# A change to a kernel

A Trainium2 kernel in Tile for eight cores. Each change is traced through the code before it is run; then its result is given, and at the end why.

## The inputs

From the reference program:

~~~python
kernel_name = 'mk_macaron_d1_jaxref_r4_8cde1e'
~~~

The reference program's inputs, by name, type and shape, before any split over the cores:

~~~text
L0_attn_x: bfloat16 [2, 2048, 256]
L0_attn_in_proj_w: bfloat16 [1024, 256]
L0_attn_conv_w: bfloat16 [512, 4]
L0_attn_conv_b: bfloat16 [512]
L0_attn_x_proj_w: bfloat16 [96, 512]
L0_attn_dt_proj_w: bfloat16 [512, 64]
L0_attn_dt_proj_b: bfloat16 [512]
L0_attn_A_log: bfloat16 [512, 16]
L0_attn_D: bfloat16 [512]
L0_attn_out_proj_w: bfloat16 [256, 512]
L0_attn_c_fc_w: bfloat16 [512, 256]
L0_attn_c_proj_w: bfloat16 [256, 512]
L0_ffn_gate_w: bfloat16 [8, 256]
L0_ffn_gate_b: bfloat16 [8]
L0_ffn_W1: bfloat16 [8, 256, 1024]
L0_ffn_b1: bfloat16 [8, 1024]
L0_ffn_W2: bfloat16 [8, 1024, 256]
L0_ffn_b2: bfloat16 [8, 256]
~~~

## The kernel

This version passes the check below. Parts that the changes do not touch are left out, as marked.

~~~python
from contextlib import ExitStack, contextmanager
import concourse.bass as bass
import concourse.tile as tile
from concourse import mybir
from concourse.kernels.custom_comms.mesh import (
    tile_mesh_allgather_device,
    tile_mesh_alltoall_device,
    tile_mesh_reducescatter_device,
)
BF = mybir.dt.bfloat16
F32 = mybir.dt.float32
U32 = mybir.dt.uint32
# ... lines 13 to 22 left out
RMS_EPS = 1.1920928955078125e-07
# ... lines 24 to 37 left out
class K:
    def __init__(self, tc, ins, outs, es):
        self.tc, self.nc, self.ins, self.out = tc, tc.nc, ins, outs[0]
        self.cst = es.enter_context(tc.sbuf_pool(name="cst", bufs=1))
        self.keep = es.enter_context(tc.sbuf_pool(name="keep", bufs=1))
        self.st = es.enter_context(tc.sbuf_pool(name="st", bufs=3))
        self.dr = es.enter_context(tc.tile_pool(name="dr", bufs=1, space=bass.MemoryType.DRAM))
        self.pa = es.enter_context(tc.psum_pool(name="pa", bufs=4))
        self.pb = es.enter_context(tc.psum_pool(name="pb", bufs=4))
# ... lines 47 to 49 left out
    def ps(self, shape, dt=F32, pool=None):
        self.nt += 1
        if pool is None:
            return self.pa.tile(shape, dt, name=f"psa{self.nt}", tag="a")
        return pool.tile(shape, dt, name=f"psb{self.nt}", tag="b")
    def setup(self):
        nc, ins, c = self.nc, self.ins, self.cst
        self.pid = nc.partition_id()
        self.b4 = (self.pid // 4) * 4
# ... lines 59 to 61 left out
        for h in range(2):
            first.append(nc.sync.dma_start(out=self.xin[:, 2 * h:2 * h + 2, :],
                                           in_=ins["L0_attn_x"][0, bass.ds(self.q * 256 + h * 1024, 256), :]
                                           .rearrange("(k p) d -> p k d", p=128)))
        gw = c.tile([8, 256], BF, name="gw")
        nc.scalar.dma_start(out=gw[:], in_=ins["L0_ffn_gate_w"][:, :])
        self.gb = c.tile([128, 8], BF, name="gb")
        nc.scalar.dma_start(out=self.gb[:], in_=ins["L0_ffn_gate_b"][:].unsqueeze(0).to_broadcast([128, 8]))
        b1b = c.tile([8, 128], BF, name="b1b")
        nc.scalar.dma_start(out=b1b[:], in_=ins["L0_ffn_b1"][0].rearrange("(k p) -> k p", p=128))
        self.b2 = c.tile([128, 256], BF, name="b2")
        nc.scalar.dma_start(out=self.b2[:], in_=ins["L0_ffn_b2"][:, :].to_broadcast([128, 256]))
        self.W1 = c.tile([128, 2, 1024], BF, name="W1")
        d = nc.sync.dma_start(out=self.W1[:], in_=ins["L0_ffn_W1"][0].rearrange("(k p) f -> p k f", p=128))
# ... lines 76 to 78 left out
        d = nc.sync.dma_start(out=self.W2[:], in_=ins["L0_ffn_W2"][0].rearrange("(k p) d -> p k d", p=128))
# ... lines 80 to 97 left out
        self.idb = c.tile([128, 128], BF, name="idb")
        nc.vector.tensor_copy(self.idb[:], self.idf[:])
# ... lines 100 to 111 left out
        nc.vector.tensor_copy(self.ecol[:], self.iof[:, bass.ds(self.pid, 1)])
        p = self.ps([128, 3, 8], BF)
        for k in range(2):
            nc.tensor.transpose(p[:, k, :], gw[:, k * 128:(k + 1) * 128], self.idb[0:8, 0:8])
        nc.tensor.transpose(p[:, 2, :], b1b[:], self.idb[0:8, 0:8])
        self.gwT = {F32: c.tile([128, 3, 8], F32, name="gwT"), BF: c.tile([128, 3, 8], BF, name="gwTb")}
        nc.scalar.copy(self.gwT[BF][:], p[:])
        nc.scalar.copy(self.gwT[F32][:], p[:])
# ... lines 120 to 123 left out
        self.ngs = c.tile([128, 8], F32, name="ngs")
        nc.scalar.activation(self.ngs[:], p[:], AF.Copy, scale=-1.0)
# ... lines 126 to 130 left out
    def tr(self, dst, srcs, ev):
# ... lines 132 to 135 left out
        for i, s in enumerate(srcs):
            nc.tensor.transpose(p[:, i, :], s, self.idb[0:w, 0:w])
        if ev == "v":
            nc.vector.tensor_copy(dst, p[:])
        else:
            nc.scalar.copy(dst, p[:])
    def warm(self, n):
        p = self.ps([128, 512], pool=self.pb)
        for i in range(n):
            self.nc.tensor.matmul(p[:], self.idb[:], self.zero[:, 0:512], start=(i == 0), stop=(i == n - 1))
    def load_mamba(self):
        nc, ins = self.nc, self.ins
        ld = nc.sync
        self.w_win = win = self.stg.tile([128, 8, 256], BF, name="win")
        d = ld.dma_start(out=win[:], in_=ins["L0_attn_in_proj_w"].rearrange("(k p) d -> p k d", p=128))
# ... lines 151 to 153 left out
        with nc.allow_non_contiguous_dma("small vectors"):
            ld.dma_start(out=small[:, :, 0:4], in_=ins["L0_attn_conv_w"].rearrange("(k p) c -> p k c", p=128))
            ld.dma_start(out=small[:, :, 4:5], in_=ins["L0_attn_conv_b"].rearrange("(k p o) -> p k o", p=128, o=1))
            ld.dma_start(out=own[:, 0:16], in_=ins["L0_attn_A_log"][:, :])
            ld.dma_start(out=own[:, 16:17], in_=ins["L0_attn_dt_proj_b"][:].unsqueeze(1))
            ld.dma_start(out=own[:, 17:18], in_=ins["L0_attn_D"][:].unsqueeze(1))
        self.w_xpw = xpw = self.stg.tile([96, 512], BF, name="xpw")
        ld.dma_start(out=xpw[:], in_=ins["L0_attn_x_proj_w"][:, :])
        self.w_dtw = dtw = self.stg.tile([128, 64], BF, name="dtw")
        ld.dma_start(out=dtw[:], in_=ins["L0_attn_dt_proj_w"][:, :])
        self.w_wo = wo = self.stg.tile([128, 2, 512], BF, name="wo")
        ld.dma_start(out=wo[:], in_=ins["L0_attn_out_proj_w"].rearrange("(k p) e -> p k e", p=128))
    def load_mlp(self, gate):
        nc, ins = self.nc, self.ins
        ld = nc.sync
        self.w_cf = cf = self.stg.tile([128, 4, 256], BF, name="cf")
        a = ld.dma_start(out=cf[:], in_=ins["L0_attn_c_fc_w"].rearrange("(k p) d -> p k d", p=128))
        self.w_cp = cp = self.stg.tile([128, 2, 512], BF, name="cp")
        b = ld.dma_start(out=cp[:], in_=ins["L0_attn_c_proj_w"].rearrange("(k p) e -> p k e", p=128))
        self.after(a, gate)
        self.after(b, gate)
    def setup_mamba(self):
# ... lines 176 to 189 left out
        for m in range(4):
            nc.tensor.transpose(p[:, m, :], xpw[:, m * 128:(m + 1) * 128], self.idb[0:96, 0:96])
        for lo, hi, to in ((0, 64, 0), (80, 96, 64), (64, 80, 80)):
            nc.scalar.copy(self.xpT[:, :, to:to + hi - lo], p[:, :, lo:hi])
        self.dtT = c.tile([64, 1, 128], BF, name="dtT")
        self.tr(self.dtT[:], [dtw[:]], "s")
        self.woT = c.tile([128, 4, 256], BF, name="woT")
        self.cfT = c.tile([128, 2, 512], BF, name="cfT")
        self.cpT = c.tile([128, 4, 256], BF, name="cpT")
        self.tr(self.woT[:].rearrange("p j (a b) -> p (j a) b", a=2),
                [wo[:, k, j * 128:(j + 1) * 128] for j in range(4) for k in range(2)], "v")
        self.tr(self.cpT[:].rearrange("p j (a b) -> p (j a) b", a=2),
                [cp[:, k, j * 128:(j + 1) * 128] for j in range(4) for k in range(2)], "s")
        self.tr(self.cfT[:].rearrange("p k (a b) -> p (k a) b", a=4),
                [cf[:, j, k * 128:(k + 1) * 128] for k in range(2) for j in range(4)], "v")
    def scale_small(self):
        nc, c = self.nc, self.cst
        small = self.w_small
        self.sm = c.tile([128, 4, 5], F32, name="sm")
        self.in_order(nc.gpsimd.tensor_copy(self.sm[:], small[:]), self.sent)
        self.wk4 = {}
    def scale_own(self, last):
        nc, c = self.nc, self.cst
# ... lines 213 to 218 stand in the diff
        self.idD = c.tile([128, 128], BF, name="idD")
        nc.gpsimd.tensor_scalar(self.idD[:], self.idb[:], so[:, 17:18], None, ALU.mult)
    def scale_taps(self, m, last=None):
        nc, win = self.nc, self.w_win
        w = self.stg.tile([128, 4, 256], BF, name=f"wk4_{m}")
        for k in range(4):
            if m == 0:
                self.in_order(nc.gpsimd.tensor_scalar(w[:, k, :], win[:, m, :], self.sm[:, m, k:k + 1], None, ALU.mult),
                              last)
            else:
                nc.scalar.activation(w[:, k, :], win[:, m, :], AF.Copy, scale=self.sm[:, m, k:k + 1])
        self.wk4[m] = w
    def setup_taps(self):
        self.WkT = self.cst.tile([128, 4, 4, 2, 128], BF, name="WkT")
        for m in range(4):
            self.tr(self.WkT[:, m].rearrange("p a b c -> p (a b) c"),
                    [self.wk4[m][:, k, h * 128:(h + 1) * 128] for k in range(4) for h in range(2)],
                    "s" if m % 2 else "v")
    def after(self, inst, *others):
        for o in others:
            self.tc.add_manual_dep(
                inst.ins, o.ins.name,
                mybir.DependencyInfo(mybir.DependencyClass.Sync, mybir.DependencyReason.DATA),
                reason="start order")
    def in_order(self, inst, *others):
        for o in others:
            self.tc.add_manual_dep(
                inst.ins, o.ins.name,
                mybir.DependencyInfo(mybir.DependencyClass.NoSync, mybir.DependencyReason.SCHED_ONLY),
                reason="issue order")
# ... lines 249 to 254 left out
    def stats(self, x, name):
        nc = self.nc
        n = x.shape[1]
        st = self.st.tile([128, n, 6], F32, name=f"{name}_st", tag=f"bnst{n}")
        mv = self.st.tile([128, n, 2], F32, name=f"{name}_mv", tag=f"bnmv{n}")
        for k in range(n):
            nc.vector.bn_stats(st[:, k, :], x[:, k, :])
        for k in range(n):
            nc.vector.bn_aggr(mv[:, k, :], st[:, k, :])
        return mv
    def rsqrt(self, out, v):
        nc = self.nc
        nc.scalar.activation(out, v, AF.Ln)
        nc.scalar.activation(out, out, AF.Exp, scale=-0.5)
    @contextmanager
    def scope(self, name, **pools):
        old = {k: getattr(self, k, None) for k in pools}
        with ExitStack() as es:
            for k, n in pools.items():
                setattr(self, k, es.enter_context(self.tc.sbuf_pool(name=f"{name}_{k}", bufs=n, reuse_waits="tile")))
# ... lines 275 to 277 left out
    def route_logits(self, li, h, x):
# ... lines 279 to 281 left out
        for t in range(2):
            p = self.ps([128, 2, 128], dt)
            for k in range(2):
                nc.tensor.transpose(p[:, k, :], x[:, 2 * h + t, k * 128:(k + 1) * 128],
                                    self.idb[:] if li == 0 else self.idf[:])
            nc.scalar.copy(xT[:, t], p[:])
        return xT
    def route_mm(self, li, xT):
        nc = self.nc
        dt = BF if li == 0 else F32
        lp = self.ps([128, 2, 8])
        for t in range(2):
            for k in range(2):
                nc.tensor.matmul(lp[:, t, :], xT[:, t, k, :], self.gwT[dt][:, k, :],
                                 start=(k == 0), stop=(k == 1))
        return lp
    def route_stats(self, li, h, x):
        nc = self.nc
# ... lines 300 to 314 stand in the diff
            eng.tensor_scalar(xnb[:, k, :], x[:, 2 * h + k, :], mv[:, k, 0:1], rs[:, k, :],
                              ALU.subtract, ALU.mult)
        return xnb, [lambda k=k: step(k) for k in range(2)]
    def route_pick(self, li, h, lp, rs, gs, fill=()):
        nc, st = self.nc, self.st
        fill = list(fill)
        lg = st.tile([128, 2, 8], F32, name=f"lg{li}{h}", tag="lg")
        for t in range(2):
            nc.vector.scalar_tensor_tensor(lg[:, t, :], lp[:, t, :], rs[:, t, :], gs[:, t, :], ALU.mult, ALU.add)
        srt = st.tile([128, 2, 8], F32, name=f"srt{li}{h}", tag="srt")
        idx = st.tile([128, 2, 8], U32, name=f"idx{li}{h}", tag="idx")
        for t in range(2):
            nc.vector.max(srt[:, t, :], lg[:, t, :])
        if fill:
            fill.pop(0)()
        for t in range(2):
            nc.vector.max_index(idx[:, t, :], srt[:, t, :], lg[:, t, :])
        ex = st.tile([128, 2, 8], F32, name=f"ex{li}{h}", tag="ex")
        nc.vector.tensor_tensor(ex[:], srt[:], srt[:, :, 0:1].to_broadcast([128, 2, 8]), ALU.subtract)
        nc.scalar.activation(ex[:], ex[:], AF.Exp)
        ri = self.keep.tile([128, 2, 2], F32, name=f"si{li}{h}", tag=f"si{h}")
        nc.vector.tensor_copy(ri[:], idx[:, :, 0:2])
        if fill:
            fill.pop(0)()
        z = st.tile([128, 2, 1], F32, name=f"z{li}{h}", tag="z")
        nc.vector.reduce_sum(z[:], ex[:], axis=AX.X)
        nc.vector.reciprocal(z[:], z[:])
        rp = self.keep.tile([128, 2, 2], F32, name=f"sp{li}{h}", tag=f"sp{h}")
        nc.vector.tensor_tensor(rp[:], ex[:, :, 0:2], z[:].to_broadcast([128, 2, 2]), ALU.mult)
        return ri, rp
    def route_send(self, li, items):
        tc, xd = self.tc, self.xd[li]
        sends = [(self.ri[li][:, h], r[0][:].rearrange("p k c -> p (k c)"), "R p c -> S p R c") for h, r, _ in items]
        sends += [(self.rp[li][:, h], r[1][:].rearrange("p k c -> p (k c)"), "R p c -> S p R c") for h, r, _ in items]
        sends += [(xd[h * 2048:(h + 1) * 2048, :], xnb[:], "R p k d -> S (R k p) d") for h, _, xnb in items]
        n = len(sends)
        with tc.collective(replica_groups=G8, shared_outs=[o for o, _, _ in sends], sems=n) as cc:
            inc = [cc.remote_dma_broadcast_einops(o, i, remote_sem=cc.sems[j], repeat=r)
                   for j, (o, i, r) in enumerate(sends)]
            self.sent = cc.last_trigger
            for j in range(n):
                cc.wait_inc(cc.sems[j], inc[j], acquire=[sends[j][0]])
    def expert_rows(self, li):
        nc, tc, wk, rot = self.nc, self.tc, self.ewk, self.erot
# ... lines 359 to 375 left out
        self.warm(6)
        inc = small("inc")
        for c in range(2):
            blocks = ct[:, 0, c * 32:(c + 1) * 32]
            nc.vector.tensor_tensor_scan(inc[:, c, :], self.ones[:, 0:32], blocks, float(c * CAP), ALU.mult, ALU.add)
        pos = small("pos")
        nc.vector.tensor_tensor(pos[:].rearrange("p c g -> p (c g)"), ct[:, 1, :],
                                inc[:].rearrange("p c g -> p (c g)"), ALU.add)
        keep = small("kept")
        for c in range(2):
            nc.vector.scalar_tensor_tensor(keep[:, c, :], pos[:, c, :], float((c + 1) * CAP), M[:, c, :],
                                           ALU.is_le, ALU.mult)
        pr = small("pr")
        for c in range(2):
            nc.gpsimd.tensor_tensor(by_token(pr[:, c, :]), rpv[:, :, :, :, c], by_token(keep[:, c, :]), ALU.mult)
        prob = small("prob", two=False)
        nc.gpsimd.tensor_tensor(prob[:], pr[:, 0, :], pr[:, 1, :], ALU.add)
        sl = small("sl")
        nc.vector.tensor_tensor(sl[:], pos[:], keep[:], ALU.mult)
        slot = small("slot", I16, two=False)
        nc.vector.scalar_tensor_tensor(slot[:], sl[:, 0, :], -1.0, sl[:, 1, :], ALU.add, ALU.add)
# ... lines 397 to 401 left out
        ohi = nc.vector.tensor_tensor(oh[:], hi[:].unsqueeze(2).to_broadcast([128, 32, NH]),
                                      self.h128[:].unsqueeze(1).to_broadcast([128, 32, NH]), ALU.is_equal)
        R = wk.tile([128, 32, 3, NH], BF, name=f"R{li}", tag="R")
        for j in range(2):
            sj = slice(16 * j, 16 * j + 16)
            nc.scalar.activation(R[:, sj, 0, :], oh[:, sj], AF.Copy, scale=self.iop[:])
            nc.gpsimd.tensor_tensor(R[:, sj, 1, :], oh[:, sj], self.blk[:, sj].unsqueeze(2).to_broadcast([128, 16, NH]),
                                    ALU.mult)
            nc.gpsimd.tensor_tensor(R[:, sj, 2, :], oh[:, sj], prob[:, sj].unsqueeze(2).to_broadcast([128, 16, NH]),
                                    ALU.mult)
        if li == 0:
            for m in (2, 3):
                self.scale_taps(m)
        inv = self.ps([128, 3, NH])
        for j in range(4):
            ohl = wk.tile([128, 128, 8], BF, name=f"ohl{li}{j}", tag=f"ohl{j}")
            nc.vector.tensor_tensor(ohl[:], lo[:, j * 8:(j + 1) * 8].unsqueeze(1).to_broadcast([128, 128, 8]),
                                    lon[:], ALU.is_equal)
            for g in range(8):
                nc.tensor.matmul(inv[:].rearrange("p a b -> p (a b)"), ohl[:, :, g],
# ... lines 422 to 428 stand in the diff
        nc.vector.scalar_tensor_tensor(tokf[:], sv[:, 1, :], 128.0, sv[:, 0, :], ALU.mult, ALU.add)
        gi = wk.tile([128, NH], U32, name=f"gi{li}", tag="gi")
        nc.vector.tensor_scalar(gi[:], tokf[:], -128.0, 0.0, ALU.add, ALU.max)
        emp = wk.tile([128, NH], F32, name=f"emp{li}", tag="emp")
        nc.vector.tensor_scalar(emp[:], tokf[:], 128.0, 16384.0, ALU.is_lt, ALU.mult)
        si = wk.tile([128, NH], U32, name=f"si{li}", tag="si")
        nc.vector.scalar_tensor_tensor(si[:], tokf[:], -128.0, emp[:], ALU.add, ALU.max)
        xg = wk.tile([128, NH, 256], BF, name=f"xg{li}", tag="xg")
        ga = [nc.gpsimd.indirect_dma_start(out=xg[:, h, :], out_offset=None, in_=xd[:, :],
                                           in_offset=bass.IndirectOffsetOnAxis(ap=gi[:, h:h + 1], axis=0))
              for h in range(NH)]
        if li == 0:
            self.zero_part(0, *ga)
            self.setup_mamba()
            self.scale_own(ga[-1])
            self.scale_taps(0, ga[-1])
        part = self.part[li]
        self.scat = []
        def turn(ch):
            XT = rot.tile([128, 2, 256], BF, name=f"XT{li}_{ch}", tag="XT")
            p = self.ps([128, 2, 2, 128], BF)
            for s in range(2):
                for k in range(2):
                    nc.tensor.transpose(p[:, k, s, :], xg[:, ch * 2 + s, k * 128:(k + 1) * 128], self.idb[:])
            nc.vector.tensor_copy(XT[:], p[:].rearrange("p k s c -> p k (s c)"))
            return XT
        def hidden(ch, XT):
            hm = rot.tile([128, 8, 256], BF, name=f"hm{li}_{ch}", tag="hm")
            for f in range(8):
# ... lines 458 to 461 left out
                if f % 2 == 0:
                    nc.scalar.activation(hm[:, f, :], p[:], AF.Relu, bias=self.b1[:, f:f + 1])
                else:
                    nc.vector.tensor_scalar(hm[:, f, :], p[:], self.b1[:, f:f + 1], 0.0, ALU.add, ALU.max)
            return hm
        def rows(ch, hm):
            for s in range(2):
                h = ch * 2 + s
                pb2 = rot.tile([128, 256], BF, name=f"pb2{li}_{h}", tag="pb2")
                nc.scalar.activation(pb2[:], self.b2[:], AF.Copy, scale=sv[:, 2, h:h + 1])
# ... lines 472 to 476 left out
                nc.vector.scalar_tensor_tensor(yb[:], p[:], sv[:, 2, h:h + 1], pb2[:], ALU.mult, ALU.add)
                sc = nc.gpsimd.indirect_dma_start(out=part[:, :],
                                                  out_offset=bass.IndirectOffsetOnAxis(ap=si[:, h:h + 1], axis=0),
                                                  in_=yb[:], in_offset=None, bounds_check=4095, oob_is_err=False)
                for o in self.scat:
                    tc.declare_no_dep(sc.ins, o.ins, reason="scatters to different rows")
                self.after(sc, *self.zeroed[li])
                self.scat.append(sc)
# ... lines 485 to 492 left out
    def combine(self, li, order, warm):
# ... lines 494 to 496 left out
        with tc.collective(replica_groups=G8, shared_outs=[r[:] for r in rcv], sems=4) as cc:
            inc = []
            for i, (h, k) in enumerate(order):
                inc.append(cc.remote_dma_broadcast_einops(rcv[i][:], pv[h, k], remote_sem=cc.sems[i],
# ... lines 501 to 504 left out
        self.warm(warm)
        def total(i, x, out):
            h, k = order[i]
            p = self.ps([128, 256], pool=self.pb)
            for r in range(8):
                nc.tensor.matmul(p[:], self.idb[:], rcv[i][:, r], start=(r == 0), stop=(r == 7))
            nc.vector.scalar_tensor_tensor(out[:, 2 * h + k, :], p[:], 0.5, x[:, 2 * h + k, :], ALU.mult, ALU.add)
        return total
    def mamba_tiles(self):
        nc, wk = self.nc, self.wk
# ... lines 515 to 528 left out
        self.ys = self.keep.tile([128, 8, 256], BF, name="ys", tag="rcv1")
        nc.gpsimd.memset(self.ys[:], 0.0)
    def norm(self, h, t, x1, between=()):
        nc, wk = self.nc, self.wk
        b = 2 * h + t
        st = self.st.tile([128, 6], F32, name=f"n{b}_st", tag="nst")
        mv = wk.tile([128, 2], F32, name=f"n{b}_mv")
        w = wk.tile([128, 2], F32, name=f"nw{b}")
        nc.vector.bn_stats(st[:], x1[:, b, :])
        for f in between:
            f()
        nc.vector.bn_aggr(mv[:], st[:])
        nc.vector.tensor_scalar(w[:, 0:1], mv[:, 1:2], LN_EPS, None, ALU.add)
        nc.vector.tensor_scalar(w[:, 1:2], mv[:, 1:2], 1.0 + RMS_EPS, RMS_EPS * LN_EPS, ALU.mult, ALU.add)
        self.rsqrt(w[:], w[:])
        self.nw[b] = mv, w
    def scaled(self, h, t, x1):
        nc, b = self.nc, 2 * h + t
        mv, w = self.nw[b]
        xm = self.xm[b] = self.wk.tile([128, 256], BF, name=f"xm{b}")
        nc.vector.tensor_scalar(xm[:], x1[:, b, :], mv[:, 0:1], w[:, 1:2], ALU.subtract, ALU.mult)
    def normed(self, h, x1, x2):
        for b in (2 * h, 2 * h + 1):
            mv, w = self.nw[b]
            self.nc.gpsimd.tensor_scalar(x2[:, b, :], x1[:, b, :], mv[:, 0:1], w[:, 0:1], ALU.subtract, ALU.mult)
    def turn(self, h, t):
        nc, tc, wk, xm, xh = self.nc, self.tc, self.wk, self.xm[2 * h + t], self.xh
        p = self.ps([128, 2, 128], BF)
        for k in range(2):
            nc.tensor.transpose(p[:, k, :], xm[:, k * 128:(k + 1) * 128], self.idb[:])
        if t:
            hs = wk.tile([128, 6], BF, name=f"hs{h}")
            nc.scalar.copy(hs[:].rearrange("p (k c) -> p k c", k=2), p[:, :, 125:128])
# ... lines 562 to 565 left out
    def halo(self, h):
# ... lines 567 to 570 left out
        nc.vector.tensor_copy(self.xh[:, :, h, 0:3].unsqueeze(1),
                              hv[:, bass.ds((self.pid // 4) * 9 + (self.q + 4 * h), 1), :]
# ... lines 573 to 583 left out
    def project(self, h, m):
# ... lines 585 to 590 left out
        nc.scalar.activation(us[:, m, :], p[:], AF.Silu, bias=self.sm[:, m, 4:5])
        nc.vector.tensor_copy(us[:, 4 + m, :], us[:, m, :])
    def send(self, h):
        nc, tc, wk = self.nc, self.tc, self.wk
# ... lines 595 to 605 left out
        bt = wk.tile([128, 32], F32, name=f"bt{h}")
        nc.vector.tensor_copy(bt[:], p[:].rearrange("p t s -> p (t s)"))
        ur, dl, Ba, cd = self.ur[h], self.dl[h], self.Ba[h], self.cd[h]
        with tc.collective(replica_groups=G8, shared_outs=[ur[:], dl[0:64], Ba[:], cd[:, :, :]], sems=4) as cc:
            n = [cc.remote_dma_broadcast_einops(dl[0:64], xl[0:64, :], remote_sem=cc.sems[0], repeat="R p t -> S p R t"),
                 cc.remote_dma_broadcast_einops(Ba[:], bt[:], remote_sem=cc.sems[1], repeat="R p t -> S p R t"),
                 cc.remote_dma_broadcast_einops(ur[:], us[:], remote_sem=cc.sems[2], rearrange="R p S t -> S p R t"),
                 cc.remote_dma_broadcast_einops(cd[:, :, :], xl[64:80, :], remote_sem=cc.sems[3],
                                                repeat="R p t -> S R p t")]
            for i, o in enumerate((dl[0:64], Ba[:], ur[:], cd[:, :, :])):
                cc.wait_inc(cc.sems[i], n[i], acquire=[o])
    def steps_a(self, h):
        nc = self.nc
        b1k = self.b4 * 256
        dlf = self.dl[h][0:64].rearrange("p r t -> p (r t)")
        self.sp = []
        for t2 in range(2):
# ... lines 623 to 630 stand in the diff
        nc = self.nc
        b1k = self.b4 * 256
        urf = self.ur[h][:].rearrange("p r t -> p (r t)")
        dtu = []
        for t2 in range(2):
            sl = slice(h * 1024 + t2 * 512, h * 1024 + (t2 + 1) * 512)
# ... lines 637 to 643 stand in the diff
            p = self.ps([128, 4, 128], BF)
            for c in range(4):
                nc.tensor.transpose(p[:, c, :], dtu[t2][:, c * 128:(c + 1) * 128], self.idb[:])
            (nc.scalar.copy if h or t2 == 0 else nc.vector.tensor_copy)(self.dtuT[:, h, t2 * 4:(t2 + 1) * 4, :], p[:])
            if h == 0 and t2 == 0:
                self.decay(0, (1,))
                self.inputs(0, 0)
            if h == 0 and t2 == 1:
                for i in range(1, 8):
                    self.inputs(0, i, split=True)
    def diag(self, h, sg):
        nc = self.nc
        if sg == 0:
            nc.gpsimd.tensor_copy(self.BT[:, h].rearrange("p (r k) s -> p r (k s)", r=4),
                                  self.Ba[h][:, bass.ds(self.b4, 4), :])
        D = self.wk.tile([128, 8, 4, 32], BF, name=f"D{h}{sg}")
        nc.gpsimd.tensor_tensor(D[:], self.m32[:].unsqueeze(1).unsqueeze(1).to_broadcast([128, 8, 4, 32]),
                                self.BT[:, h, :, 4 * sg:4 * sg + 4].unsqueeze(3).to_broadcast([128, 8, 4, 32]),
                                ALU.mult)
        self.D[h].append(D)
    def decay(self, n, halves=None):
        h, s = n // 16, n % 16
        if n not in self.dA:
            self.dA[n] = self.rot.tile([128, 1024], F32, name=f"dA{n}", tag="dA")
        for lo, hi in [(t2 * 512, t2 * 512 + 512) for t2 in halves] if halves else [(0, 1024)]:
            self.nc.scalar.activation(self.dA[n][:, lo:hi], self.dt[:, h * 1024 + lo:h * 1024 + hi], AF.Exp,
                                      scale=self.A[:, s:s + 1])
    def inputs(self, gr, i, split=False):
# ... lines 672 to 676 left out
        p = self.ps([128, 4, 4, 32])
        for c in range(4):
            nc.tensor.matmul(p[:, c], self.dtuT[32 * j:32 * j + 32, h, cq * 4 + c, :],
                             D[32 * j:32 * j + 32, cq * 4 + c, :, :], start=True, stop=True,
                             tile_position=(32 * j, 0))
        o, src = self.dB[gr][:, :, cq * 4:cq * 4 + 4, j, :], p[:].rearrange("p c s t -> p s c t")
        if split and j % 2:
            nc.vector.tensor_copy(o, src)
        else:
            nc.scalar.copy(o, src)
    def load_C(self, gr):
        nc, h, sg = self.nc, gr // 4, gr % 4
        Cb = self.Cb[gr] = self.rot2.tile([128, 4, 1024], BF, name=f"Cb{gr}", tag="Cb")
        for s in range(4):
            nc.sync.dma_start(out=Cb[:, s].rearrange("p (r t) -> p r t", r=4),
                              in_=self.cd[h][bass.ds(self.b4, 4), 4 * sg + s, :].unsqueeze(0)
                              .to_broadcast([128, 4, 256]))
# ... lines 694 to 699 stand in the diff
            for t2 in range(2):
                nc.tensor.matmul(self.yp[h][t2][:], self.idD[:], urf[:, bass.ds(self.b4 * 256 + t2 * 512, 512)],
                                 start=False, stop=False)
        for t2 in halves:
            nc.tensor.matmul(self.yp[h][t2][:], self.idb[:], self.g[n][:, t2 * 512:(t2 + 1) * 512],
# ... lines 705 to 713 stand in the diff
    def scan(self, hooks):
        nc = self.nc
        for n in range(32):
            h, s, gr, si = n // 16, n % 16, n // 4, n % 4
            if si == 0 and gr < 7:
                self.load_C(gr + 1)
            if n + 1 < 32 and n + 1 not in self.dA:
                self.decay(n + 1)
            H = self.rot4.tile([128, 1024], BF, name=f"H{n}", tag="H")
# ... lines 723 to 733 stand in the diff
            if h == 0:
                nc.gpsimd.tensor_copy(self.hl[:, s:s + 1], H[:, 1023:1024])
            if gr < 7:
                for i in ((0, 1, 2), (3, 4, 5), (6, 7), ())[si]:
                    self.inputs(gr + 1, i)
            if n >= 3:
                self.collect(n - 3)
            if n in hooks:
                hooks[n]()
        self.collect(29)
        self.collect(30)
        self.collect(31, (0,))
        self.collect(31, (1,))
    def back_gate(self, h):
        nc = self.nc
        yz = self.yz = self.wk.tile([128, 4, 256], BF, name=f"yz{h}", tag="yz")
        for t in range(2):
            sl = slice(t * 128, t * 128 + 128)
            nc.vector.tensor_tensor(yz[:, :, sl], self.yr[h][:, bass.ds(self.b4, 4), sl], self.zs[h][:, :, sl],
                                    ALU.mult)
    def pair(self, h, w, dt=F32):
        if h:
# ... lines 756 to 795 stand in the diff
        if e2 == 0:
            self.hd = self.wk.tile([128, 4, 256], BF, name=f"hd{h}", tag="hd")
        p = self.ps([128, 2, 256])
        for e in range(2):
            for k in range(2):
                nc.tensor.matmul(p[:, e, :], self.cfT[:, k, (2 * e2 + e) * 128:(2 * e2 + e + 1) * 128],
# ... lines 802 to 815 stand in the diff
            self.nc.vector.scalar_tensor_tensor(x, self.po[t][:], self.ms[:, t, :], x, ALU.mult, ALU.add)
    def run(self):
        nc, tc = self.nc, self.tc
        nc.scalar.preload_act_table_set("natural_log_exp_and_others")
        x1 = self.keep.tile([128, 4, 256], F32, name="x1")
        x2 = self.keep.tile([128, 4, 256], F32, name="x2")
        xo = self.keep.tile([128, 4, 256], BF, name="xo")
        E = mybir.EngineType
        with tc.manual_schedule(engines={E.PE, E.Activation, E.DVE}):
            self.setup()
            with self.scope("ld", stg=1, wk=1):
                self.load_mamba()
                x = self.xin
# ... lines 829 to 838 stand in the diff
                self.route_send(0, [(h, rt[h], nm[h][0]) for h in range(2)])
                self.scale_small()
                self.scale_taps(1)
                with self.scope("moe0", ewk=1, erot=3):
                    self.expert_rows(0)
                    total = self.combine(0, FRONT, 12)
            with self.scope("mb", wk=1, rot=3, rot2=2, rot4=5):
                self.mamba(total, x1, x2)
            with self.scope("fin", wk=1):
                with self.scope("moe1", ewk=1, erot=3):
                    self.expert_rows(1)
                    total = self.combine(1, [(0, 0), (0, 1), (1, 0), (1, 1)], 10)
                    for i in range(4):
                        total(i, x1, xo)
                    self.gather_out(xo)
# ... lines 854 to 860 stand in the diff
            fill = [lambda: self.scaled(*FRONT[i - 1], x1), lambda: self.turn(*FRONT[i - 2])]
            self.norm(h, t, x1, fill[:min(i, 2)])
        for m2 in range(2):
            self.gates_mm(0, m2)
        self.scaled(*FRONT[3], x1)
        self.turn(*FRONT[2])
        self.halo(0)
        for m in range(4):
            self.project(0, m)
            if m == 0:
                self.turn(*FRONT[3])
            if m == 1:
                for m2 in range(2):
                    self.gates_act(0, m2)
            if m == 2:
                self.halo(1)
# ... lines 877 to 879 left out
        for m2 in range(2):
            self.gates_act(1, m2)
        for m in range(4):
            self.project(1, m)
        nc.scalar.preload_act_table_set("natural_log_exp_and_others")
        self.steps_a(0)
        self.send(1)
        self.warm(7)
        self.load_C(0)
        for sg in range(4):
            self.diag(0, sg)
        for sg in range(2):
            self.diag(1, sg)
        self.steps_b(0)
        for h in range(2):
            self.normed(h, x1, x2)
# ... lines 896 to 906 stand in the diff
            r["l"] = self.route_mm(1, r["t"])
        def both(*fs):
            def f():
                for g in fs:
                    g()
            return f
        self.scan({
            4: lambda: self.diag(1, 2),
# ... lines 915 to 924 stand in the diff
            27: lambda: self.back_add(0, x1),
            28: both(turn, stats),
# ... lines 927 to 937 stand in the diff
        self.back_down(1)
        self.back_add(1, x1)
        xT = self.route_logits(1, 1, x1)
# ... lines 941 to 951 stand in the diff
        with tc.collective(replica_groups=G8, shared_outs=[x[:] for x in xa], sems=2) as cc:
            inc = [cc.remote_dma_broadcast_einops(xa[h][:], xo[:, 2 * h:2 * h + 2, :].rearrange("p k d -> p (k d)"),
                                                  remote_sem=cc.sems[h], repeat="R p c -> S p R c") for h in range(2)]
            for h in range(2):
                cc.wait_inc(cc.sems[h], inc[h], acquire=[xa[h][:]])
        for h in range(2):
            for b in range(2):
                nc.sync.dma_start(
                    out=self.out[b, h * 1024:(h + 1) * 1024, :].rearrange("(q k p) d -> p (q k) d", p=128, k=2),
                    in_=xa[h][:, b * 4:(b + 1) * 4, :].rearrange("p q (k d) -> p (q k) d", k=2))
def kernel(tc, ins, outs):
    with ExitStack() as es:
        K(tc, ins, outs, es).run()
~~~

## The check

Each version is built for the chip and then run in the instruction-level simulator with its race detector on. The run must end, and the outputs must be finite and agree with the reference within bounds. A version can fail by a data race, a semaphore race, a deadlock, NaN or inf, wrong values, a read of memory that it has not written, or a refusal by the build. The simulator fills memory that was never written with NaN and refuses most reads of bytes that still belong to an earlier tile. Tile gives a tile its slot at its first write; tiles of one tag take their slots in the order in which the code first writes them, while other ready work may be reordered; a deadlock over slots is found when the kernel is built.

## Change 1, to the kernel above

~~~diff
--- before.py
+++ after.py
@@ -213,6 +213,10 @@
         so = c.tile([128, 18], F32, name="so")
         self.in_order(nc.gpsimd.tensor_copy(so[:], self.w_own[:]), last)
         self.dt_b = so[:, 16:17]
+        self.c30 = c.tile([128, 1], F32, name="c30")
+        nc.gpsimd.memset(self.c30[:], 30.0)
+        self.dt_b30 = c.tile([128, 1], F32, name="dt_b30")
+        nc.gpsimd.tensor_scalar(self.dt_b30[:], self.dt_b, -1.0, 30.0, ALU.mult, ALU.add)
         self.A = c.tile([128, 16], F32, name="A")
         nc.scalar.activation(self.A[:], so[:, 0:16], AF.Exp)
         nc.gpsimd.tensor_scalar(self.A[:], self.A[:], -1.0, None, ALU.mult)
@@ -300,15 +304,14 @@
         mv = self.stats(x[:, 2 * h:2 * h + 2], f"m{li}{h}")
         rs = self.st.tile([128, 2, 1], F32, name=f"rs{li}{h}", tag="mrs")
         nc.vector.tensor_scalar(rs[:], mv[:, :, 1:2], LN_EPS, None, ALU.add)
+        gs = self.st.tile([128, 2, 8], F32, name=f"gs{li}{h}", tag="gs")
+        for t in range(2):
+            nc.vector.tensor_scalar(gs[:, t, :], self.ngs[:], mv[:, t, 0:1], None, ALU.mult)
         self.rsqrt(rs[:], rs[:])
-        return mv, rs
-    def route_shift(self, li, h, mv, rs):
-        nc = self.nc
-        gs = self.st.tile([128, 2, 8], F32, name=f"gs{li}{h}", tag="gs")
-        for t in range(2):
-            nc.vector.tensor_scalar(gs[:, t, :], self.ngs[:], mv[:, t, 0:1], rs[:, t, :], ALU.mult, ALU.mult)
-        nc.vector.tensor_tensor(gs[:], gs[:], self.gb[:].unsqueeze(1).to_broadcast([128, 2, 8]), ALU.add)
-        return gs
+        return mv, rs, gs
+    def route_shift(self, mv, rs, gs):
+        for t in range(2):
+            self.nc.vector.scalar_tensor_tensor(gs[:, t, :], gs[:, t, :], rs[:, t, :], self.gb[:], ALU.mult, ALU.add)
     def route_norm(self, li, h, x, mv, rs, eng):
         xnb = self.keep.tile([128, 2, 256], BF, name=f"xnb{li}{h}", tag=f"xnb{h}")
         def step(k):
@@ -422,7 +425,7 @@
                                  R[:, j * 8 + g].rearrange("p a b -> p (a b)"),
                                  start=(j + g == 0), stop=(j * 8 + g == 31))
         if li:
-            self.warm(16)
+            self.warm(12)
         sv = wk.tile([128, 3, NH], F32, name=f"sv{li}", tag="sv")
         nc.vector.tensor_copy(sv[:], inv[:])
         tokf = wk.tile([128, NH], F32, name=f"tokf{li}", tag="tokf")
@@ -623,8 +626,12 @@
             p = self.ps([128, 512])
             nc.tensor.matmul(p[:], self.dtT[:, 0, :], dlf[:, bass.ds(b1k + t2 * 512, 512)], start=True, stop=True)
             m = self.rot2.tile([128, 512], F32, name=f"spm{h}{t2}", tag="spm")
-            nc.vector.tensor_scalar(m[:], p[:], self.dt_b, 30.0, ALU.add, ALU.min)
-            nc.scalar.activation(m[:], m[:], AF.Exp)
+            if h:
+                nc.scalar.activation(m[:], p[:], AF.Relu, scale=-1.0, bias=self.dt_b30[:])
+                nc.scalar.activation(m[:], m[:], AF.Exp, scale=-1.0, bias=self.c30[:])
+            else:
+                nc.vector.tensor_scalar(m[:], p[:], self.dt_b, 30.0, ALU.add, ALU.min)
+                nc.scalar.activation(m[:], m[:], AF.Exp)
             nc.scalar.activation(m[:], m[:], AF.Ln, bias=1.0)
             self.sp.append((p, m))
     def steps_b(self, h):
@@ -637,7 +644,7 @@
             p, m = self.sp[t2]
             nc.vector.scalar_tensor_tensor(self.dt[:, sl], p[:], self.dt_b, m[:], ALU.add, ALU.max)
             dtu.append(self.rot2.tile([128, 512], BF, name=f"dtu{h}{t2}", tag="dtu"))
-            nc.vector.tensor_tensor(dtu[t2][:], self.dt[:, sl], urf[:, bass.ds(b1k + t2 * 512, 512)], ALU.mult)
+            (nc.gpsimd if h else nc.vector).tensor_tensor(dtu[t2][:], self.dt[:, sl], urf[:, bass.ds(b1k + t2 * 512, 512)], ALU.mult)
         for t2 in range(2):
             if h == 0 and t2 == 0:
                 self.decay(0, (0,))
@@ -694,6 +701,7 @@
     def collect(self, n, halves=(0, 1)):
         nc, h, s = self.nc, n // 16, n % 16
         if s == 0:
+            self.evac = []
             self.yp[h] = [self.ps([128, 512], pool=self.pb) for _ in range(2)]
         if s == 1:
             urf = self.ur[h][:].rearrange("p r t -> p (r t)")
@@ -705,9 +713,13 @@
                              start=(s == 0), stop=(s == 15))
             if s == 15:
                 for r in range(2):
-                    (nc.vector.tensor_copy if h and r else nc.scalar.copy)(
+                    e = (nc.vector.tensor_copy if h and r else nc.scalar.copy)(
                         self.ys[:, bass.ds(self.b4 + 2 * t2 + r, 1), :].rearrange("p r t -> p (r t)"),
                         self.yp[h][t2][:, r * 256:(r + 1) * 256])
+                    for o, other in self.evac:
+                        if (h and r) != other:
+                            self.tc.declare_no_dep(e.ins, o.ins, reason="different slots")
+                    self.evac.append((e, h and r))
         if s == 15 and 1 in halves:
             yr = self.yr[h] = self.keep.tile([128, 8, 256], BF, name=f"yr{h}", tag="rcv0")
             tile_mesh_alltoall_device(self.tc, yr[:], self.ys[:], replica_groups=G8)
@@ -723,11 +735,12 @@
             g = self.g[n] = self.rot4.tile([128, 1024], BF, name=f"g{n}", tag="g")
             b = self.dB[gr][:, si].rearrange("p c j t -> p (c j t)")
             init = self.hl[:, s:s + 1] if h else 0.0
-            for t2 in range(2 if n == 31 else 1):
-                sl = slice(t2 * 512, t2 * 512 + 512) if n == 31 else slice(0, 1024)
-                sc = nc.vector.tensor_tensor_scan(H[:, sl], self.dA[n][:, sl], b[:, sl], H[:, 511:512] if t2 else init,
-                                                  ALU.mult, ALU.add)
-                (nc.vector if n in (3, 6, 15, 30, 31) else nc.gpsimd).tensor_tensor(
+            parts = [slice(0, 512), slice(512, 1024)] if n == 31 else [slice(0, 1024)]
+            for sl in parts:
+                sc = nc.vector.tensor_tensor_scan(H[:, sl], self.dA[n][:, sl], b[:, sl],
+                                                  H[:, 511:512] if sl.start else init, ALU.mult, ALU.add)
+            for sl in parts:
+                (nc.vector if n in (15, 30, 31) else nc.gpsimd).tensor_tensor(
                     g[:, sl], H[:, sl], self.Cb[gr][:, si, sl], ALU.mult)
             if n == 5:
                 self.zero_part(1, sc)
@@ -756,40 +769,46 @@
             return [self.ps([128, w], dt) for _ in range(2)]
         p = self.ps([128, 2, w], dt)
         return [p[:, 0], p[:, 1]]
+    def back_split(self, h, x2):
+        nc, wk = self.nc, self.wk
+        x2 = x2[:, 2 * h:2 * h + 2]
+        self.xhi[h] = wk.tile([128, 2, 256], BF, name=f"xhi{h}")
+        self.xlo[h] = wk.tile([128, 2, 256], BF, name=f"xlo{h}")
+        nc.scalar.copy(self.xhi[h][:], x2)
+        nc.gpsimd.tensor_tensor(self.xlo[h][:], x2, self.xhi[h][:], ALU.subtract)
     def back_out(self, h):
         nc = self.nc
         p = self.po = self.pair(h, 256)
         for t in range(2):
+            for x in (self.xhi[h], self.xlo[h]):
+                nc.tensor.matmul(p[t][:], self.idb[:], x[:, t, :], start=(x is self.xhi[h]), stop=False)
             for m in range(4):
                 nc.tensor.matmul(p[t][:], self.yz[:, m, t * 128:(t + 1) * 128], self.woT[:, m, :],
-                                 start=(m == 0), stop=(m == 3))
-    def back_turn(self, h, x2):
+                                 start=False, stop=(m == 3))
+    def back_turn(self, h):
         nc, wk = self.nc, self.wk
-        xb = wk.tile([128, 2, 256], BF, name=f"xb{h}", tag="xb")
+        xb = self.xb = wk.tile([128, 2, 256], BF, name=f"xb{h}", tag="xb")
         hT = self.hT = wk.tile([128, 2, 256], BF, name=f"hT{h}", tag="hT")
         for t in range(2):
-            nc.vector.tensor_tensor(xb[:, t], x2[:, 2 * h + t], self.po[t][:], ALU.add)
+            (nc.vector.tensor_copy if h and t else nc.scalar.copy)(xb[:, t], self.po[t][:])
         pT = self.pair(h, 256, BF)
         for t in range(2):
             for k in range(2):
                 nc.tensor.transpose(pT[t][:, k * 128:(k + 1) * 128], xb[:, t, k * 128:(k + 1) * 128], self.idb[:])
             o, src = hT[:, :, t * 128:(t + 1) * 128], pT[t][:].rearrange("p (k c) -> p k c", k=2)
-            if h and t:
-                nc.vector.tensor_copy(o, src)
-            else:
-                nc.scalar.copy(o, src)
-        for t in range(2):
-            nc.vector.tensor_tensor(x2[:, 2 * h + t], x2[:, 2 * h + t], self.po[t][:], ALU.add)
-    def back_stats(self, h, x1, x2):
-        nc = self.nc
-        x1, x2 = x1[:, 2 * h:2 * h + 2], x2[:, 2 * h:2 * h + 2]
-        nc.gpsimd.tensor_tensor(x1, x1, x2, ALU.add)
-        self.mvr = self.stats(x2, f"r{h}")
+            (nc.vector.tensor_copy if h and t else nc.scalar.copy)(o, src)
+    def back_stats(self, h, x1):
+        nc = self.nc
+        ss = self.ss = self.st.tile([128, 2], F32, name=f"ss{h}", tag="ss")
+        sq = self.wk.tile([128, 256], BF, name=f"sq{h}", tag="sq")
+        for t in range(2):
+            x = x1[:, 2 * h + t]
+            nc.scalar.activation(sq[:], self.po[t][:], AF.Square, accum_out=ss[:, t:t + 1])
+            nc.vector.tensor_tensor(x, x, self.po[t][:], ALU.add)
     def back_scale(self, h):
-        nc, mv = self.nc, self.mvr
+        nc = self.nc
         ms = self.ms = self.st.tile([128, 2, 1], F32, name=f"rms{h}", tag="rms")
-        nc.vector.tensor_tensor(ms[:], mv[:, :, 0:1], mv[:, :, 0:1], ALU.mult)
-        nc.vector.scalar_tensor_tensor(ms[:], ms[:], RMS_EPS, mv[:, :, 1:2], ALU.add, ALU.add)
+        nc.vector.tensor_scalar(ms[:].rearrange("p t o -> p (t o)"), self.ss[:], 1.0 / 256, RMS_EPS, ALU.mult, ALU.add)
         nc.vector.reciprocal(ms[:], ms[:])
     def back_up(self, h, e2):
         nc = self.nc
@@ -802,14 +821,19 @@
                                  self.hT[:, k, :], start=(k == 0), stop=(k == 1))
         r = self.rot2.tile([128, 2, 256], BF, name=f"mr{h}{e2}", tag="mr")
         nc.scalar.activation(r[:], p[:], AF.Relu)
-        nc.vector.tensor_tensor(self.hd[:, 2 * e2:2 * e2 + 2, :], r[:], r[:], ALU.mult)
+        o = self.hd[:, 2 * e2:2 * e2 + 2, :]
+        if h:
+            nc.vector.tensor_tensor(o, r[:], r[:], ALU.mult)
+        else:
+            nc.scalar.activation(o, r[:], AF.Square)
     def back_down(self, h):
         nc = self.nc
         p = self.po = self.pair(h, 256)
-        for t in range(2):
-            for e in range(4):
-                nc.tensor.matmul(p[t][:], self.hd[:, e, t * 128:(t + 1) * 128], self.cpT[:, e, :],
-                                 start=(e == 0), stop=(e == 3))
+        for es in (((0, 1), (2, 3)) if h else (range(4),)):
+            for t in range(2):
+                for e in es:
+                    nc.tensor.matmul(p[t][:], self.hd[:, e, t * 128:(t + 1) * 128], self.cpT[:, e, :],
+                                     start=(e == 0), stop=(e == 3))
     def back_add(self, h, x1):
         for t in range(2):
             x = x1[:, 2 * h + t]
@@ -829,10 +853,10 @@
                 xT = [self.route_logits(0, h, x) for h in range(2)]
                 lp = [self.route_mm(0, xT[h]) for h in range(2)]
                 sv = [self.route_stats(0, h, x) for h in range(2)]
-                gs = [self.route_shift(0, h, *sv[h]) for h in range(2)]
-                nm = [self.route_norm(0, h, x, *sv[h], nc.vector) for h in range(2)]
-                rt = [self.route_pick(0, 0, lp[0], sv[0][1], gs[0]),
-                      self.route_pick(0, 1, lp[1], sv[1][1], gs[1], nm[0][1])]
+                for h in range(2):
+                    self.route_shift(*sv[h])
+                nm = [self.route_norm(0, h, x, *sv[h][:2], nc.vector) for h in range(2)]
+                rt = [self.route_pick(0, 0, lp[0], *sv[0][1:]), self.route_pick(0, 1, lp[1], *sv[1][1:], nm[0][1])]
                 self.warm(8)
                 for f in nm[1][1]:
                     f()
@@ -854,7 +878,7 @@
     def mamba(self, total, x1, x2):
         nc = self.nc
         self.zp, self.ha, self.yr, self.yp, self.dA, self.dB, self.Cb, self.g = {}, {}, {}, {}, {}, {}, {}, {}
-        self.xm, self.nw = {}, {}
+        self.xm, self.nw, self.xhi, self.xlo = {}, {}, {}, {}
         self.mamba_tiles()
         for i, (h, t) in enumerate(FRONT):
             total(i, self.xin, x1)
@@ -896,11 +920,11 @@
         r = {}
         def stats():
             r["s"] = self.route_stats(1, 0, x1)
-            r["n"], fs = self.route_norm(1, 0, x1, *r["s"], nc.gpsimd)
+            r["n"], fs = self.route_norm(1, 0, x1, *r["s"][:2], nc.gpsimd)
             for f in fs:
                 f()
         def shift():
-            r["g"] = self.route_shift(1, 0, *r["s"])
+            self.route_shift(*r["s"])
         def turn():
             r["t"] = self.route_logits(1, 0, x1)
         def logits():
@@ -915,10 +939,12 @@
             7: lambda: self.diag(1, 3),
             8: lambda: self.steps_a(1),
             9: lambda: self.steps_b(1),
+            13: lambda: self.back_split(0, x2),
+            14: lambda: self.back_split(1, x2),
             20: lambda: self.back_gate(0),
             21: lambda: self.back_out(0),
-            22: lambda: self.back_turn(0, x2),
-            23: both(lambda: self.back_stats(0, x1, x2), lambda: self.back_scale(0)),
+            22: lambda: self.back_turn(0),
+            23: both(lambda: self.back_stats(0, x1), lambda: self.back_scale(0)),
             24: lambda: self.back_up(0, 0),
             25: lambda: self.back_up(0, 1),
             26: lambda: self.back_down(0),
@@ -927,11 +953,11 @@
             29: both(logits, shift),
         })
         self.warm(7)
-        self.route_send(1, [(0, self.route_pick(1, 0, r["l"], r["s"][1], r["g"]), r["n"])])
+        self.route_send(1, [(0, self.route_pick(1, 0, r["l"], *r["s"][1:]), r["n"])])
         self.back_gate(1)
         self.back_out(1)
-        self.back_turn(1, x2)
-        self.back_stats(1, x1, x2)
+        self.back_turn(1)
+        self.back_stats(1, x1)
         self.back_up(1, 0)
         self.back_up(1, 1)
         self.back_scale(1)
@@ -941,11 +967,11 @@
         lp = self.route_mm(1, xT)
         self.warm(6)
         sv = self.route_stats(1, 1, x1)
-        xnb, fs = self.route_norm(1, 1, x1, *sv, nc.gpsimd)
+        xnb, fs = self.route_norm(1, 1, x1, *sv[:2], nc.gpsimd)
         for f in fs:
             f()
-        gs = self.route_shift(1, 1, *sv)
-        self.route_send(1, [(1, self.route_pick(1, 1, lp, sv[1], gs), xnb)])
+        self.route_shift(*sv)
+        self.route_send(1, [(1, self.route_pick(1, 1, lp, *sv[1:]), xnb)])
     def gather_out(self, xo):
         nc, tc = self.nc, self.tc
         xa = [self.wk.tile([128, 8, 512], BF, name=f"xa{h}") for h in range(2)]
~~~

### Trace

1. Hunks in order.
 - `scale_own`: new `c30` and `dt_b30`, [128,1] F32 in `cst`.
 - `route_stats` now makes `gs` (tag "gs") and returns three values; `route_shift` finishes it in place.
 - `warm(16)` becomes `warm(12)`.
 - `steps_a`: for h=1 the clamp moves to ScalarE.
 - `steps_b`: for h=1 `dtu` is formed on GpSimd.
 - `collect`: an `evac` list and `declare_no_dep` among copies from `yp` into `ys`.
 - `scan`: for n=31 both scans precede both products; n=3 and n=6 move their product to GpSimd.
 - `back_*`: `x2` is split into bf16 `xhi`/`xlo` and added in PSUM; `Square` with `accum_out` replaces the statistics; a squaring moves engine; `back_down(1)` interleaves.
 - Callers follow, with hooks 13 and 14 added.

2. Is the ScalarE clamp the same function? With v = p + dt_b, `dt_b30` is 30 - dt_b. `AF.Relu, scale=-1.0, bias=self.dt_b30[:]` gives relu(30 - v). Then `AF.Exp, scale=-1.0, bias=self.c30[:]` gives exp(30 - relu(30 - v)) = exp(min(v, 30)). The following `AF.Ln, bias=1.0` is unchanged. The Trainium skill's ScalarE page defines activation as func(scale*in + bias) with [128,1] pointer operands, so the operands are legal. Both bias tiles are written in `scale_own`, called from `expert_rows(0)`, long before hook 8 runs `steps_a(1)`.

3. Routing values. Formerly gs = ngs*mean*rs + gb. Now `route_stats` writes ngs*mean for t=0 and 1 before `rsqrt`, and `route_shift` computes gs*rs + gb. These agree. In `*sv[0][1:]` the tuple yields rs, gs, matching `lp, rs, gs`; `nm[0][1]` remains `fill`. `*r["s"][:2]` feeds mv, rs to `route_norm`. Hook 28 runs `stats`, hook 29 runs `shift`, so gs exists by then. Tag "gs" has three slots in `st`, with two tiles per layer. No arity mismatch remains.

4. `dtu` on GpSimd for h=1: operands are `self.dt[:, sl]` in SBUF, `urf` in SBUF and an SBUF output. No PSUM operand reaches GpSimd, and `diag` already uses `bass.ds(self.b4, 4)` on that engine. The transposes read `dtu[t2]` afterwards through tracked tiles.

5. Scan at n=31: parts are 0:512 and 512:1024. The first scan uses `init` because `sl.start` is 0; the second uses `H[:, 511:512]`, written by the first. Both products follow on VectorE, and `collect(31, (0,))` reads the first half of g. For n=0 and n=16 there is one part of 1024, init 0.0 or `hl`. At n=5, `sc` is the sole scan. That hunk only reorders.

6. `back_split`: `xhi` is ScalarE's bf16 rounding of `x2`, `xlo` is GpSimd's difference. Who writes `x2`? `self.normed(h, x1, x2)` for both halves before the scan; hooks 13 and 14 precede `back_out(0)` at 21 and `back_out(1)` after the scan. Both dicts are initialised in `mamba`. About 16 bits of `x2` survive, finer than the bf16 operands beside it.

7. PSUM groups in `back_out`. For h=0 `pair` gives one [128,2,256] F32 tile, exactly one 2 KiB bank. t=0 issues xhi with start, xlo, then m=0..3 with stop at m=3; only then does t=1 start. The second start clears bits, not data, and group 0 is finished. For h=1 the tiles are two banks. `back_down(1)` interleaves e=(0,1) for t=0, t=1, then (2,3). Would t=1's start damage t=0's open group? `return [self.ps([128, w], dt) for _ in range(2)]` gives separate banks. For h=0 `es` is range(4) in one trip, as before.

8. `back_turn`/`back_stats` on `po`. For h=1: two `po` banks and two `pT` banks fill the four "a" slots. `back_up(1, 0)` then needs a slot, released by `back_turn`, whose ScalarE and VectorE reads of `pT` are coded earlier. No cycle arises. For h=0, hook 22 uses one `po` and one `pT`; at n=23 `inputs` has an empty tuple, so hook 23's reads come before pressure. `ss` has both columns written by `accum_out=ss[:, t:t + 1]`, and ss/256 + eps equals the old mean² + var + eps. `po` already contains `x2`, so x1 += po equals the old x1 += x2 + out. No printed line reads the old sum in `x2` later.

9. `back_up`: for h=0 ScalarE squares `r` into bf16 `hd`. `r` is SBUF, and the output width is unchanged.

10. `collect`: `evac` is reset at s==0, thus at n=0 and n=16. For h=0, `h and r` is always 0, so nothing is declared. For h=1, t2=0: r=0 is ScalarE (0), r=1 is VectorE (1), declared independent of the first. At t2=1: r=0 is declared against t0r1, and r=1 against t0r0 and t1r0. Are the `ys` writes disjoint? `bass.ds(self.b4 + 2 * t2 + r, 1)` gives b4+0, 1, 2, 3. They are.

11. What of their PSUM reads? t0r0 and t0r1 read columns 0:256 and 256:512 of `self.yp[1][0]`, one bank, all quadrants, on ScalarE and VectorE. The Trainium skill's PSUM page says two engines reading the same bank and quadrant together collide, reads included. The condition `(h and r) != other` does not exclude equal t2. If `declare_no_dep` also drops the bank edge, the two copies may overlap. If it affects only data dependence, the bank serialisation remains. No printed line decides its reach. Both accesses are reads, so no data access is lost by ordering rules alone.

12. Does the all-to-all still wait on all four writes? Each write covers one slot of eight, so none replaces the others as writer of all of `ys`; the reader has an overlap with each. The earlier all-to-all's read of `ys` versus these writes is not among the declared pairs.

13. Weighing: arithmetic, shapes, slots and groups all close. The one open risk is the same-bank read pair of step 11, which would be a bank conflict under B. The riskiest new access otherwise is the independent `ys` write, closed by `self.b4 + 2 * t2 + r`. The forecast leans to a pass, with a bank conflict the main alternative.

Verdict before the run: it passes the check (chance of passing: 60 in 100).

### Result

The version failed with a data race.

~~~text
concourse.bass_interp.WorkerRaceCondition: Worker process crashed during simulation: 1 (exit code 1), 2 (exit code 1), 3 (exit code 1), 4 (exit code 1), 5 (exit code 1), 6 (exit code 1), 7 (exit code 1), 8 (exit code 1)
Worker 1 raised bass_rust.PsumBankConflict: PSUM bank conflict (core 0): DVE READ(psb162_1945) and the earlier Activation READ(psb162_1945) both use PSUM bank 4, partitions 0-31, and nothing orders them: the earlier instruction is Activation instruction #219 and engine DVE is only synchronized with Activation instructions through #218. Two engines may not access one 2048-byte PSUM bank within the same 32-partition quadrant at the same time, reads included and whether or not their bytes overlap (here partitions 0-127 on Activation and 0-127 on DVE): the bank is one single-ported RAM per partiti [cut]
Prior Instruction I-2256 : ACT TensorCopy wait:S[PE_88]>=864 out=[dt.bfloat16@ys_1036_set:R[Activation_tmp_5085][[2048, 128], [1, 256]]] in=[dt.float32@psb162_1945_set:[[512, 128], [1, 256]]]  update:S[Activation_88]++1 layer=timed_kernel
Current Instruction I-2257 : DVE TensorCopy wait:S[PE_88]>=864 out=[dt.bfloat16@ys_1036_set:R[DVE_tmp_5127][[2048, 128], [1, 256]]] in=[dt.float32@psb162_1945_set+256:[[512, 128], [1, 256]]]  update:S[DVE_88]++1 layer=timed_kernel
Prior Instruction Traceback:
File "kernel.py", line 990, in kernel
K(tc, ins, outs, es).run()
File "kernel.py", line 870, in run
self.mamba(total, x1, x2)
File "kernel.py", line 937, in mamba
~~~

## Trying a fix

Step 11 found it. At h = 1 the Activation `TensorCopy` I-2256 and the DVE one I-2257, its input at +256, read the same `psb162_1945`, PSUM bank 4. The condition `(h and r) != other` must also require different `t2`, keeping the order between copies of one bank.

~~~diff
--- before.py
+++ after.py
@@ -717,8 +717,8 @@
                         self.ys[:, bass.ds(self.b4 + 2 * t2 + r, 1), :].rearrange("p r t -> p (r t)"),
                         self.yp[h][t2][:, r * 256:(r + 1) * 256])
-                    for o, other in self.evac:
-                        if (h and r) != other:
+                    for o, other, half in self.evac:
+                        if (h and r) != other and half != t2:
                             self.tc.declare_no_dep(e.ins, o.ins, reason="different slots")
-                    self.evac.append((e, h and r))
+                    self.evac.append((e, h and r, t2))
         if s == 15 and 1 in halves:
             yr = self.yr[h] = self.keep.tile([128, 8, 256], BF, name=f"yr{h}", tag="rcv0")
~~~

The two copies of each `yp[1][t2]` keep their dependency, so DVE waits for Activation within a bank. The declared pairs left have different `t2`: two `yp` tiles in separate banks, and different slots of `ys`. The last DVE copy follows its Activation partner, and queue order puts the other two before them, so the all-to-all stays covered. No tile or slot is added. The main risk is a later fault in the unreached tail, such as `back_turn(1)` or `back_stats(1, x1)`. Chance of passing: 87 in 100.

The patched version passed the check.

The run confirms that one more condition on the declared pairs removes the conflict and exposes no other fault under this check; the patched version was not run on a chip. It cures the fault and keeps the independence between copies of different `t2`, for instance `t2` = 1, `r` = 0 against `t2` = 0, `r` = 1. The overlap of two copies out of one bank is given up. Other hunks passed together; none was tested alone.

## Why change 1 failed

The rule that decides the case is that PSUM is kept apart by bank and quadrant, not by address, and reads against reads count. It comes from the Trainium skill's PSUM page. The reason string speaks of slots of `ys`, but the declaration covers the whole instruction pair. Before the change no such declaration stood here, so Tile's tracking of same-bank accesses ordered the two copies. On hardware an overlap of the two reads would be a fault too: that page reports the collision error for a ScalarE read with a VectorE read at disjoint columns of one bank, with readers mostly getting wrong data.

The trace in hindsight. Step 11 found the pair, the shared bank and the rule, then left it open: "If it affects only data dependence, the bank serialisation remains. No printed line decides its reach." That split was assumed. The printed lines offered no second guard: the call names two instructions, `e.ins` and `o.ins`, not a buffer, and no printed line adds a wait of its own between these copies. Tile's same-bank serialisation is itself a dependence between instructions, so dropping the pair's dependence drops it.

Step 11's "Both accesses are reads, so no data access is lost by ordering rules alone" is a false comfort, since the PSUM page it cites counts reads against reads. Step 10 checked disjointness only in `ys`, the output side. Step 13 then ranked the conflict below a pass.

Step 5's "That hunk only reorders" is also false: the hunk moves the products of n=3 and n=6 from VectorE to GpSimd, as step 1 says. The patched version keeps that move and passes, so it is not the fault.

To carry over. When a change declares two instructions on different engines independent because their outputs are disjoint, check every other operand they share, above all a PSUM bank: two engines reading disjoint columns of one bank in the same 32-partition quadrant still need an order.
